# A change to a kernel

A Trainium2 kernel in raw Bass. Each change is traced through the code before it is run; then its result is given, and at the end why.

## The inputs

From the reference program:

~~~python
kernel_name = 'mk_cond_resid_d2_seqx_r2_b08f0a'
~~~

The reference program's inputs, by name, type and shape:

~~~text
x: float32 [128, 128, 512]
cond_1024: float32 [128, 512]
L0_cond_conv_b: float32 [512]
L0_cond_Wp: float32 [512, 128]
L0_cond_bp: float32 [128]
L0_cond_Ws: float32 [512, 64]
L0_cond_bs: float32 [64]
L0_cond_A_log: float32 [64]
L0_cond_dt_log: float32 [64]
L0_cond_Wo: float32 [64, 512]
L0_cond_bo: float32 [512]
L1_cond_Wx: float32 [512, 512]
L1_cond_Wh: float32 [512, 512]
L1_cond_b: float32 [512]
~~~

## The kernel

This version passes the check below.

~~~python
from contextlib import ExitStack
import concourse.bass as bass
from concourse import mybir
F32 = mybir.dt.float32
F32R = mybir.dt.float32r
U32 = mybir.dt.uint32
ALU = mybir.AluOpType
ACT = mybir.ActivationFunctionType
BATCH = 128
TIME = 128
D = 512
N = 64
P = 128
KC = D // P
RING = 4
CH = 8
PER_BANK = 4
BANKS = P // PER_BANK
G = 4
GROUPS = TIME // G
SOFT_SLOTS = 2
EARLY = 2
LAST = KC - 1
VECTORS = 2 * KC + 5
WP = 3 * N
SLOTS = 4
PAIRS = BANKS // 2
LAG = 2
LOAD = 2 * 16
DMA = 16
def wait(engine, sem, value):
    if not isinstance(value, int) or value > 0:
        engine.wait_ge(sem, value)
def build(nc, x_rev, x_dtb, hankel, h0_t, vectors, Wp, Ws, Wo, Wx, Wh, b, out):
    ctx = ExitStack()
    with ctx:
        def sb(stack, name, shape, dt=F32):
            return stack.enter_context(nc.sbuf_tensor(name, shape, dt))
        def sem(name):
            return ctx.enter_context(nc.semaphore(name))
        bank = [ctx.enter_context(nc.psum_tensor(f"bank{i}", [P, 512], F32)) for i in range(8)]
        CONV = bank[0:4]
        TURN, PROJ = bank[4:6], bank[6:8]
        LAST_TURN, LAST_PROJ = bank[0:2] + bank[7:8], bank[2:5]
        ZB, HB, XB, UB = bank[0:2], bank[2:4], bank[6:8] + bank[4:6], bank[5]
        FIRST_XB = (bank[6], bank[5], bank[6], bank[5])
        bc = sb(ctx, "bc", [P, TIME * BATCH])
        ident = sb(ctx, "ident", [P, P])
        wp_hi = sb(ctx, "wp_hi", [P, LAST, WP], F32R)
        with ExitStack() as unsplit_wp:
            wp_f = sb(unsplit_wp, "wp_f", [P, KC, WP])
        wp_lo = sb(ctx, "wp_lo", [P, LAST, WP], F32R)
        wp_last = sb(ctx, "wp_last", [P, WP])
        with ExitStack() as split:
            turned_hl = sb(split, "turned_hl", [P, 2, 2, 512], F32R)
        turned = sb(ctx, "turned", [P, SLOTS, 512])
        vec = sb(ctx, "vec", [P, VECTORS])
        bo_c, bp_c, bs_c, logs = vec[:, 0:KC], vec[:, KC:KC + 2], vec[0:N, KC + 2:KC + 3], vec[:, KC + 3:KC + 5]
        conv_b = vec[:, KC + 5:]
        rates = sb(ctx, "rates", [P, 4])
        rates_e = sb(ctx, "rates_e", [P, 2])
        ws_hl = sb(ctx, "ws_hl", [P, KC, 2 * N], F32R)
        wx_hi = sb(ctx, "wx_hi", [P, KC, D], F32R)
        wh_hi = sb(ctx, "wh_hi", [P, KC, D], F32R)
        hT_hi = sb(ctx, "hT_hi", [P, KC, BATCH], F32R)
        with ExitStack() as unsplit:
            wx_f = sb(unsplit, "wx_f", [P, KC, D])
            wh_f = sb(unsplit, "wh_f", [P, KC, D])
            h0_f = sb(unsplit, "h0_f", [P, KC, BATCH])
            wo_f = sb(unsplit, "wo_f", [P, D])
            ws_f = sb(unsplit, "ws_f", [P, KC, N])
        wx_lo = sb(ctx, "wx_lo", [P, KC, D], F32R)
        wh_lo = sb(ctx, "wh_lo", [P, KC, D], F32R)
        hT_lo = sb(ctx, "hT_lo", [P, KC, BATCH], F32R)
        wo_lo = sb(ctx, "wo_lo", [P, D], F32R)
        wo_hi = sb(ctx, "wo_hi", [P, D], F32R)
        soft_slots = sb(ctx, "soft_slots", [P, SOFT_SLOTS, 512])
        with ExitStack() as first:
            conv = sb(first, "conv", [P, P, P])
            ring = sb(first, "ring", [P, RING, 2, CH * P])
        x1_f1 = sb(ctx, "x1_f1", [P, KC, G, BATCH])
        u_lo = sb(ctx, "u_lo", [N, G * BATCH])
        u_sum = sb(ctx, "u_sum", [P, G * BATCH])
        v_f = sb(ctx, "v_f", [P, G, BATCH])
        s_f = sb(ctx, "s_f", [P, G, BATCH])
        y_f = sb(ctx, "y_f", [P, G * BATCH])
        y_hl = sb(ctx, "y_hl", [P, G * BATCH], F32R)
        x1_f0 = sb(ctx, "x1_f0", [P, KC, G, BATCH])
        x1_hi = sb(ctx, "x1_hi", [P, KC, G, BATCH], F32R)
        x_f1 = sb(ctx, "x_f1", [P, KC, G, BATCH])
        b_rows = sb(ctx, "b_rows", [P, D])
        z_f = sb(ctx, "z_f", [P, D])
        h_f = sb(ctx, "h_f", [P, D])
        c_f = sb(ctx, "c_f", [P, G * BATCH])
        with ExitStack() as gap:
            sb(gap, "gap", [P, 6, 512])
            x1_lo = sb(gap, "x1_lo", [P, KC, G, BATCH], F32R)
            x_f0 = sb(gap, "x_f0", [P, KC, G, BATCH])
            x_hi = sb(gap, "x_hi", [P, KC, G, BATCH], F32R)
            x_lo = sb(gap, "x_lo", [P, KC, G, BATCH], F32R)
        x_f, x1_f = (x_f0, x_f1), (x1_f0, x1_f1)
        def soft(q):
            return soft_slots[:, q if isinstance(q, int) and q < EARLY else 0]
        def rows_of_b(par):
            return slice(N, P) if par else slice(0, N)
        def rows_of_c(par):
            return rows_of_b(1 - par)
        def f(ap):
            return ap.bitcast(F32)
        def t_part(slot):
            return ring[:, slot, 0].rearrange("p (j l i) -> p j l i", j=CH // 2, i=2)
        def x_part(slot):
            return ring[:, slot, 1].rearrange("p (d b) -> p d b", d=CH)
        def conv_room(c, m):
            if c % 2 == 0:
                return conv[:, bass.ts(m, PER_BANK)]
            return conv[:, :, bass.ts(m, PER_BANK)]
        def conv_out(c, m):
            if c % 2 == 0:
                return CONV[m % 4][:].rearrange("p (d l) -> p d l", d=PER_BANK)
            return CONV[m % 4][:].rearrange("p (d l) -> p l d", d=PER_BANK)
        def conv_at(c, t):
            return conv[:, :, t] if c % 2 == 0 else conv[:, t]
        def turn_bank(c, m):
            return LAST_TURN[m % 3] if c == LAST else TURN[m % 2]
        def proj_bank(c, m):
            return LAST_PROJ[m % 3] if c == LAST else PROJ[m % 2]
        def turned_slot(c, m):
            return turned[:, (BANKS * c + m) % SLOTS]
        ring_loaded = [sem(f"ring_loaded{i}") for i in range(RING)]
        conv_done = sem("conv_done")
        conv_copied_act = sem("conv_copied_act")
        conv_copied_dve = sem("conv_copied_dve")
        turn_done = sem("turn_done")
        turn_copied = sem("turn_copied")
        turn_rest = sem("turn_rest")
        wp_ready = sem("wp_ready")
        wp_loaded = sem("wp_loaded")
        proj_done = sem("proj_done")
        proj_added = sem("proj_added")
        ident_zero = sem("ident_zero")
        ident_ready = sem("ident_ready")
        vec_loaded = sem("vec_loaded")
        ws_wo_loaded = sem("ws_wo_loaded")
        rate_step = sem("rate_step")
        rate_act = sem("rate_act")
        wo_scaled = sem("wo_scaled")
        wx_loaded = sem("wx_loaded")
        wh_loaded = sem("wh_loaded")
        h0_loaded = sem("h0_loaded")
        b_loaded = sem("b_loaded")
        pool_step = sem("pool_step")
        weights_ready = sem("weights_ready")
        abs_ready = sem("abs_ready")
        exp_ready = sem("exp_ready")
        ln_ready = sem("ln_ready")
        b_ready = sem("b_ready")
        x_loaded = [sem(f"x_loaded{i}") for i in range(2)]
        xhi_ready = sem("xhi_ready")
        xlo_ready = sem("xlo_ready")
        u_done = sem("u_done")
        ulo_ready = sem("ulo_ready")
        usum_ready = sem("usum_ready")
        c_ready = sem("c_ready")
        v_ready = sem("v_ready")
        s_ready = sem("s_ready")
        y_ready = sem("y_ready")
        yhi_ready = sem("yhi_ready")
        ylo_ready = sem("ylo_ready")
        wo_done = sem("wo_done")
        x1_ready = sem("x1_ready")
        x1hi_ready = sem("x1hi_ready")
        x1lo_ready = sem("x1lo_ready")
        z_done = sem("z_done")
        zsum_ready = sem("zsum_ready")
        h_ready = sem("h_ready")
        ht_done = sem("ht_done")
        hthi_ready = sem("hthi_ready")
        htlo_ready = sem("htlo_ready")
        out_ready = sem("out_ready")
        stored = [sem(f"stored{i}") for i in range(2)]
        def groups(engine, body):
            body(0, 0, True, False, EARLY)
            body(1, 1, True, False, EARLY)
            with engine.Fori(1, PAIRS - EARLY) as pair:
                body(2 * pair, 0, False, False, pair + EARLY)
                body(2 * pair + 1, 1, False, False, pair + EARLY)
            for g in range(GROUPS - 2 * EARLY, GROUPS):
                body(g, g % 2, False, g == GROUPS - 1, None)
        def toeplitz(n):
            return bass.AP(hankel.tensor, n * (CH // 2 * 4 * P), [[2, P], [4 * P, CH // 2], [1, 2 * TIME]])
        block = ctx.enter_context(nc.Block())
        @block.sync
        def _(sp):
            def load_ring(n, slot):
                sp.dma_start(ring[:, slot, 0].rearrange("p (j k) -> p j k", j=CH // 2), toeplitz(n)).then_inc(ring_loaded[slot], DMA)
                sp.dma_start(x_part(slot), x_rev[:, bass.ds(n * CH, CH), :]).then_inc(ring_loaded[slot], DMA)
            for n in range(RING):
                load_ring(n, n)
                if n == 1:
                    sp.dma_start(vec[:], vectors).then_inc(vec_loaded, DMA)
            sp.dma_start(wp_f[:], Wp.rearrange("(c p) n -> p c n", p=P)).then_inc(wp_loaded, DMA)
            for n in range(RING, D // CH):
                sp.wait_ge(conv_done, CH // PER_BANK * (n - RING + 1))
                load_ring(n, n % RING)
                if n == 20:
                    sp.dma_start(wo_f[0:N, :], Wo).then_inc(ws_wo_loaded, DMA)
                    sp.dma_start(ws_f[:], Ws.rearrange("(c p) n -> p c n", p=P)).then_inc(ws_wo_loaded, DMA)
                if n == 24:
                    sp.dma_start(wx_f[:], Wx.rearrange("(c p) n -> p c n", p=P)).then_inc(wx_loaded, DMA)
                if n == 28:
                    sp.dma_start(wh_f[:], Wh.rearrange("(c p) n -> p c n", p=P)).then_inc(wh_loaded, DMA)
                    sp.dma_start(h0_f[:], h0_t.rearrange("(c p) b -> p c b", p=P)).then_inc(h0_loaded, DMA)
            def load_x(g, slot):
                sp.dma_start(x_f[slot][:], x_dtb[:, bass.ds(g * G, G), :].rearrange("(c p) t b -> p c t b", p=P))\
                  .then_inc(x_loaded[slot], DMA)
            sp.wait_ge(conv_done, BANKS * KC - 4)
            load_x(0, 0)
            sp.wait_ge(turn_done, BANKS * LAST + 24)
            load_x(1, 1)
            sp.dma_start(b_rows[:], b.partition_broadcast(P)).then_inc(b_loaded, DMA)
            def stores_and_loads(g, par, first, last, q):
                if not (last or (isinstance(g, int) and g == GROUPS - 2)):
                    sp.wait_ge(x1_ready, KC * (g + 1))
                    load_x(g + 2, par)
                for s in range(0, G, 1 if last else G):
                    n = 1 if last else G
                    sp.wait_ge(out_ready, G * g + s + n)
                    sp.dma_start(out[:, bass.ds(g * G + s, n), :].rearrange("(c p) t b -> p c t b", p=P),
                                 x1_f[par][:, :, s:s + n]).then_inc(stored[par], DMA)
            groups(sp, stores_and_loads)
            sp.wait_ge(stored[0], DMA * (GROUPS // 2))
            sp.wait_ge(stored[1], DMA * (GROUPS // 2 - 1 + G))
        @block.gpsimd
        def _(pool):
            nc.gpsimd.memset(ident[:], 0.0).then_inc(ident_zero, 1)
            pool.wait_ge(ident_zero, 1)
            nc.gpsimd.affine_select(out=ident[:], in_=ident[:], compare_op=ALU.not_equal, fill=1.0, base=0,
                                    pattern=[[-1, P]], channel_multiplier=1).then_inc(ident_ready, 1)
            pool.wait_ge(wp_loaded, DMA)
            nc.gpsimd.tensor_copy(wp_hi[:], wp_f[:, 0:LAST]).then_inc(wp_ready, 1)
            pool.wait_ge(wp_ready, 1)
            nc.gpsimd.tensor_tensor(wp_lo[:], wp_f[:, 0:LAST], f(wp_hi[:]), ALU.subtract).then_inc(wp_ready, 1)
            pool.wait_ge(ws_wo_loaded, 2 * DMA)
            nc.gpsimd.tensor_copy(ws_hl[:, :, 0:N], ws_f[:]).then_inc(pool_step, 1)
            pool.wait_ge(pool_step, 1)
            nc.gpsimd.tensor_tensor(ws_hl[:, :, N:2 * N], ws_f[:], f(ws_hl[:, :, 0:N]), ALU.subtract)\
              .then_inc(weights_ready, 1)
            pool.wait_ge(wo_scaled, 2)
            pool.wait_ge(weights_ready, 1)
            nc.gpsimd.tensor_copy(wo_hi[:], wo_f[:]).then_inc(pool_step, 1)
            pool.wait_ge(pool_step, 2)
            nc.gpsimd.tensor_tensor(wo_lo[:], wo_f[:], f(wo_hi[:]), ALU.subtract).then_inc(weights_ready, 1)
            pool.wait_ge(wx_loaded, DMA)
            nc.gpsimd.tensor_copy(wx_hi[:], wx_f[:]).then_inc(pool_step, 1)
            pool.wait_ge(pool_step, 3)
            nc.gpsimd.tensor_tensor(wx_lo[:], wx_f[:], f(wx_hi[:]), ALU.subtract).then_inc(weights_ready, 1)
            pool.wait_ge(wh_loaded, DMA)
            nc.gpsimd.tensor_copy(wh_hi[:], wh_f[:]).then_inc(pool_step, 1)
            pool.wait_ge(pool_step, 4)
            nc.gpsimd.tensor_tensor(wh_lo[:], wh_f[:], f(wh_hi[:]), ALU.subtract).then_inc(weights_ready, 1)
            pool.wait_ge(h0_loaded, DMA)
            nc.gpsimd.tensor_copy(hT_hi[:], h0_f[:]).then_inc(hthi_ready, 1)
            pool.wait_ge(hthi_ready, 1)
            nc.gpsimd.tensor_tensor(hT_lo[:], h0_f[:], f(hT_hi[:]), ALU.subtract).then_inc(htlo_ready, 1)
            def split_x(g, par):
                pool.wait_ge(x_loaded[par], DMA)
                wait(pool, u_done, g)
                nc.gpsimd.tensor_copy(x_hi[:], x_f[par][:]).then_inc(xhi_ready, 1)
            def x_rest(g, par):
                pool.wait_ge(xhi_ready, g + 1)
                nc.gpsimd.tensor_tensor(x_lo[:], x_f[par][:], f(x_hi[:]), ALU.subtract).then_inc(xlo_ready, 1)
            def x1_rest(g, par, chunks=range(KC)):
                for c in chunks:
                    pool.wait_ge(x1hi_ready, KC * g + c + 1)
                    nc.gpsimd.tensor_tensor(x1_lo[:, c], x1_f[par][:, c], f(x1_hi[:, c]), ALU.subtract)\
                      .then_inc(x1lo_ready, 1)
            pool.wait_ge(conv_done, BANKS * KC - 2)
            split_x(0, 0)
            pool.wait_ge(conv_done, BANKS * KC)
            x_rest(0, 0)
            x1_rest(0, 0)
            split_x(1, 1)
            x_rest(1, 1)
            with pool.Fori(0, GROUPS // 2 - 1) as pair:
                for g, par in ((2 * pair + 1, 1), (2 * pair + 2, 0)):
                    x1_rest(g, par)
                    x_rest(g + 1, 1 - par)
            x1_rest(GROUPS - 1, 1)
        @block.scalar
        def _(act):
            nc.scalar.preload_act_table_set("natural_log_exp_and_others")
            act.wait_ge(rate_step, 1)
            nc.scalar.activation(rates_e[:], rates[:, 0:2], ACT.Exp).then_inc(rate_act, 1)
            act.wait_ge(rate_act, 1)
            nc.scalar.activation(rates[:, 2:4], rates_e[:], ACT.Ln, bias=1.0).then_inc(rate_act, 1)
            def copy_conv(c, m):
                act.wait_ge(conv_done, BANKS * c + m + 1)
                nc.scalar.copy(conv_room(c, m), conv_out(c, m))\
                  .then_inc(conv_copied_act, 1)
            def copy_turned(c, m):
                act.wait_ge(turn_done, BANKS * c + m + 1)
                out = turned_slot(c, m) if c == LAST else turned_hl[:, 0, m % 2]
                nc.scalar.activation(out, turn_bank(c, m)[:], ACT.Identity, bias=conv_b[:, c:c + 1])\
                  .then_inc(turn_copied, 1)
            act.wait_ge(vec_loaded, DMA)
            for m in range(0, BANKS, 2):
                copy_conv(0, m)
            for c in range(KC - 1):
                for m in range(BANKS):
                    copy_turned(c, m)
                    copy_conv(c + 1, m)
            nc.scalar.preload_act_table_set("exp_and_others")
            def u_copy(g):
                act.wait_ge(u_done, g + 1)
                nc.scalar.copy(u_lo[:], UB[N:P, :]).then_inc(ulo_ready, 1)
            def tanh_c(g, par):
                wait(act, y_ready, g)
                cols = bass.ds(g * (G * BATCH), G * BATCH)
                nc.scalar.activation(c_f[N:P, :], bc[rows_of_c(par), cols], ACT.Tanh).then_inc(c_ready, 1)
            def soft_exp(q):
                act.wait_ge(abs_ready, 2 * q + 2)
                nc.scalar.activation(soft(q), soft(q), ACT.Exp, scale=-1.0).then_inc(exp_ready, 1)
            def soft_ln(q):
                act.wait_ge(exp_ready, q + 1)
                nc.scalar.activation(soft(q), soft(q), ACT.Ln, bias=1.0).then_inc(ln_ready, 1)
            def split_x(g, par):
                act.wait_ge(x_loaded[par], DMA * ((g - par) // 2 + 1) if isinstance(g, int) else (g - par) * (DMA // 2) + DMA)
                wait(act, u_done, g)
                nc.scalar.copy(x_hi[:], x_f[par][:]).then_inc(xhi_ready, 1)
            def y_copy(g):
                act.wait_ge(y_ready, g + 1)
                wait(act, wo_done, KC * g)
                nc.scalar.copy(y_hl[N:P, :], y_f[N:P, :]).then_inc(yhi_ready, 1)
            def x1_copy(g, par, chunks=range(KC)):
                for c in chunks:
                    act.wait_ge(x1_ready, KC * g + c + 1)
                    nc.scalar.copy(x1_hi[:, c], x1_f[par][:, c]).then_inc(x1hi_ready, 1)
            for m in range(BANKS):
                copy_turned(LAST, m)
                if m == 3:
                    act.wait_ge(proj_added, BANKS * LAST + 1)
                    c_0 = bc[rows_of_c(0), 0:G * BATCH]
                    nc.scalar.activation(c_0, c_0, ACT.Tanh).then_inc(c_ready, 1)
                    nc.scalar.preload_act_table_set("natural_log_exp_and_others")
                if m in (5, 7):
                    soft_exp((m - 5) // 2)
                if m in (6, 8):
                    soft_ln((m - 6) // 2)
                if m == 8:
                    nc.scalar.preload_act_table_set("exp_and_others")
                if m == 9:
                    u_copy(0)
                if m == 15:
                    y_copy(0)
                if m in (20, 21, 24, 25):
                    x1_copy(0, 0, ((20, 21, 24, 25).index(m),))
            def steps(g, par, first, last, q):
                for s in range(G):
                    t = g * G + s
                    act.wait_ge(zsum_ready, t + 1)
                    nc.scalar.activation(h_f[:], z_f[:], ACT.Tanh).then_inc(h_ready, 1)
                    if s == 2 and not last:
                        y_copy(g + 1)
                    act.wait_ge(ht_done, t + 1)
                    nc.scalar.copy(hT_hi[:], HB[s % 2][:].rearrange("p (c b) -> p c b", c=KC)).then_inc(hthi_ready, 1)
                    if last:
                        continue
                    if q is not None and par == 0 and s == 3:
                        nc.scalar.preload_act_table_set("natural_log_exp_and_others")
                        soft_ln(q)
                        nc.scalar.preload_act_table_set("exp_and_others")
                    if s == 0:
                        u_copy(g + 1)
                        tanh_c(g + 1, 1 - par)
                        if q is not None and par == 0:
                            soft_exp(q)
                    if s == 2:
                        x1_copy(g + 1, 1 - par)
                    if s == 1 and not (isinstance(g, int) and g == GROUPS - 2):
                        split_x(g + 2, par)
            groups(act, steps)
        @block.vector
        def _(dve):
            dve.wait_ge(vec_loaded, DMA)
            nc.vector.scalar_tensor_tensor(out=rates[:, 0:2], in0=logs, scalar=-1.0, in1=logs, op0=ALU.mult, op1=ALU.min)\
              .then_inc(rate_step, 1)
            dve.wait_ge(rate_act, 2)
            nc.vector.scalar_tensor_tensor(out=rates_e[:], in0=logs, scalar=0.0, in1=rates[:, 2:4], op0=ALU.max, op1=ALU.add)\
              .then_inc(rate_step, 1)
            dve.wait_ge(rate_step, 2)
            nc.vector.tensor_tensor(rates[:, 0:1], rates_e[:, 0:1], rates_e[:, 1:2], ALU.mult).then_inc(rate_step, 1)
            dve.wait_ge(rate_step, 3)
            nc.vector.tensor_scalar(rates[:, 1:2], rates[:, 0:1], -1.0, 1.0, ALU.mult, ALU.add).then_inc(rate_step, 1)
            decay = rates[N:P, 1:2]
            def copy_conv(c, m):
                dve.wait_ge(conv_done, BANKS * c + m + 1)
                nc.vector.tensor_copy(conv_room(c, m), conv_out(c, m))\
                  .then_inc(conv_copied_dve, 1)
            def add_proj(c, m):
                dve.wait_ge(proj_done, BANKS * c + m + 1)
                cols = bass.ts(m, 512)
                if c == 0:
                    nc.vector.tensor_scalar(bc[:, cols], proj_bank(c, m)[:], bp_c[:, m % 2:m % 2 + 1], None, ALU.add)\
                      .then_inc(proj_added, 1)
                else:
                    nc.vector.tensor_tensor(bc[:, cols], proj_bank(c, m)[:], bc[:, cols], ALU.add).then_inc(proj_added, 1)
            def turn_rest_of(c, m):
                dve.wait_ge(turn_copied, BANKS * c + m + 1)
                nc.vector.scalar_tensor_tensor(out=turned_hl[:, 1, m % 2], in0=turn_bank(c, m)[:], scalar=conv_b[:, c:c + 1],
                                               in1=f(turned_hl[:, 0, m % 2]), op0=ALU.add, op1=ALU.subtract)\
                  .then_inc(turn_rest, 1)
            for m in range(1, BANKS, 2):
                copy_conv(0, m)
            for c in range(KC - 1):
                for m in range(BANKS):
                    turn_rest_of(c, m)
                    if m > 0:
                        add_proj(c, m - 1)
                add_proj(c, BANKS - 1)
                if c == 1:
                    dve.wait_ge(ws_wo_loaded, 2 * DMA)
                    nc.vector.tensor_scalar(wo_f[N:P, :], wo_f[0:N, :], rates_e[0:N, 1:2], None, ALU.mult)\
                      .then_inc(wo_scaled, 1)
                    dve.wait_ge(wo_scaled, 1)
                    nc.vector.tensor_scalar(wo_f[0:N, :], wo_f[0:N, :], rates_e[0:N, 1:2], None, ALU.mult)\
                      .then_inc(wo_scaled, 1)
            def soft_abs(q, par):
                rows = rows_of_b(par)
                nc.vector.tensor_scalar(soft(q)[rows, :].bitcast(U32), bc[rows, bass.ds((2 * q + par) * 512, 512)].bitcast(U32),
                                        0x7fffffff, None, ALU.bitwise_and).then_inc(abs_ready, 1)
            def soft_sum(q, par):
                dve.wait_ge(ln_ready, q + 1)
                rows = rows_of_b(par)
                v = bc[rows, bass.ds((2 * q + par) * 512, 512)]
                nc.vector.scalar_tensor_tensor(out=v, in0=v, scalar=0.0, in1=soft(q)[rows, :], op0=ALU.max, op1=ALU.add)\
                  .then_inc(b_ready, 1)
            def u_to_v(g, par):
                dve.wait_ge(ulo_ready, g + 1)
                rows = rows_of_b(par)
                nc.vector.scalar_tensor_tensor(out=u_sum[rows, :], in0=UB[0:N, :], scalar=bs_c, in1=u_lo[:],
                                               op0=ALU.add, op1=ALU.add).then_inc(usum_ready, 1)
                dve.wait_ge(usum_ready, g + 1)
                cols = bass.ds(g * (G * BATCH), G * BATCH)
                nc.vector.tensor_tensor(v_f[N:P].rearrange("p t b -> p (t b)"), u_sum[rows, :], bc[rows, cols], ALU.mult)\
                  .then_inc(v_ready, 1)
                dve.wait_ge(v_ready, g + 1)
            def state(g, s):
                if isinstance(g, int) and g == 0 and s == 0:
                    nc.vector.tensor_copy(s_f[N:P, 0], v_f[N:P, 0]).then_inc(s_ready, 1)
                else:
                    dve.wait_ge(s_ready, G * g + s)
                    nc.vector.scalar_tensor_tensor(out=s_f[N:P, s], in0=s_f[N:P, (s - 1) % G], scalar=decay,
                                                   in1=v_f[N:P, s], op0=ALU.mult, op1=ALU.add).then_inc(s_ready, 1)
            def state_to_y(g):
                dve.wait_ge(s_ready, G * (g + 1))
                dve.wait_ge(c_ready, g + 1)
                c = bc[rows_of_c(0), 0:G * BATCH] if isinstance(g, int) and g == 0 else c_f[N:P, :]
                nc.vector.tensor_tensor(y_f[N:P, :], s_f[N:P].rearrange("p t b -> p (t b)"), c, ALU.mult)\
                  .then_inc(y_ready, 1)
            def y_rest(g):
                dve.wait_ge(yhi_ready, g + 1)
                nc.vector.tensor_tensor(y_hl[0:N, :], y_f[N:P, :], f(y_hl[N:P, :]), ALU.subtract).then_inc(ylo_ready, 1)
            def x1_sum(g, par, chunks):
                if 0 in chunks:
                    if isinstance(g, int):
                        wait(dve, stored[par], DMA * ((g - par) // 2))
                    else:
                        dve.wait_ge(stored[par], (g - par) * (DMA // 2))
                banks = FIRST_XB if isinstance(g, int) and g == 0 else XB
                for c in chunks:
                    dve.wait_ge(wo_done, KC * g + c + 1)
                    nc.vector.scalar_tensor_tensor(out=x1_f[par][:, c].rearrange("p t b -> p (t b)"), in0=banks[c][:],
                                                   scalar=bo_c[:, c:c + 1],
                                                   in1=x_f[par][:, c].rearrange("p t b -> p (t b)"),
                                                   op0=ALU.add, op1=ALU.add).then_inc(x1_ready, 1)
            summed = {6: (0, 0), 7: (0, 1), 8: (1, 0), 10: (1, 1)}
            for m in range(BANKS):
                add_proj(LAST, m)
                if m < 2 * EARLY:
                    dve.wait_ge(proj_added, BANKS * LAST + m + 1)
                    soft_abs(m // 2, m % 2)
                if m in summed:
                    soft_sum(*summed[m])
                if m == 9:
                    dve.wait_ge(b_ready, 1)
                    u_to_v(0, 0)
                if m in (10, 11):
                    state(0, 2 * (m - 10))
                    state(0, 2 * (m - 10) + 1)
                if m == 12:
                    state_to_y(0)
                if m == 14:
                    y_rest(0)
                if m in (17, 18, 21, 22):
                    x1_sum(0, 0, ((17, 18, 21, 22).index(m),))
            dve.wait_ge(b_loaded, DMA)
            def steps(g, par, first, last, q):
                for s in range(G):
                    t = g * G + s
                    turned_h = HB[s % 2][:].rearrange("p (c b) -> p c b", c=KC)
                    dve.wait_ge(z_done, t + 1)
                    nc.vector.tensor_tensor(z_f[:], ZB[s % 2][:], b_rows[:], ALU.add).then_inc(zsum_ready, 1)
                    if s == 2 and not last:
                        y_rest(g + 1)
                    if q is not None and s == 0 and par == 0:
                        soft_abs(q, 0)
                        soft_abs(q, 1)
                    if q is not None and s < 2 and par == 1:
                        soft_sum(q, s)
                    dve.wait_ge(hthi_ready, t + 2)
                    nc.vector.tensor_tensor(hT_lo[:], turned_h, f(hT_hi[:]), ALU.subtract).then_inc(htlo_ready, 1)
                    if s == 2 and not last:
                        x1_sum(g + 1, 1 - par, range(0, 2))
                    nc.vector.tensor_tensor(x1_f[par][:, :, s, :], turned_h, x1_f[par][:, :, s, :], ALU.add)\
                      .then_inc(out_ready, 1)
                    if last:
                        continue
                    if s == 0:
                        u_to_v(g + 1, 1 - par)
                        state(g + 1, 0)
                        state(g + 1, 1)
                    if s == 1:
                        state(g + 1, 2)
                        state(g + 1, 3)
                        state_to_y(g + 1)
                    if s == 2:
                        x1_sum(g + 1, 1 - par, range(2, KC))
            groups(dve, steps)
        @block.tensor
        def _(pe):
            pe.wait_ge(ident_ready, 1)
            def convolution(c, m):
                for d in range(PER_BANK * m, PER_BANK * (m + 1)):
                    n = P // CH * c + d // CH
                    slot = n % RING
                    if d % CH == 0:
                        pe.wait_ge(ring_loaded[slot], LOAD * (n // RING + 1))
                    if d % PER_BANK == 0 and m >= 4:
                        if c > 0:
                            pe.wait_ge(conv_copied_act, BANKS // 2 + BANKS * (c - 1) + m - 3)
                        elif m % 2 == 0:
                            pe.wait_ge(conv_copied_act, (m - 4) // 2 + 1)
                        else:
                            pe.wait_ge(conv_copied_dve, (m - 4) // 2 + 1)
                    mm = nc.tensor.matmul(CONV[m % 4][:, bass.ts(d % PER_BANK, TIME)], x_part(slot)[:, d % CH],
                                          t_part(slot)[:, d % CH // 2, :, d % 2], start=True, stop=True)
                mm.then_inc(conv_done, 1)
            def turn(c, m):
                if m == 0:
                    pe.wait_ge(conv_copied_act, BANKS // 2 + BANKS * c)
                    pe.wait_ge(conv_copied_dve, BANKS // 2)
                if c == LAST:
                    pe.wait_ge(turn_copied, BANKS * c + m - 2)
                    if m == 2:
                        pe.wait_ge(proj_added, BANKS * c)
                wait(pe, turn_rest, min(BANKS * c + m - 1, BANKS * LAST))
                for i in range(PER_BANK):
                    mm = nc.tensor.transpose(turn_bank(c, m)[:, bass.ts(i, P)], conv_at(c, m * PER_BANK + i), ident[:])
                mm.then_inc(turn_done, 1)
            def project(c, n):
                out, cols = proj_bank(c, n)[:], slice(n % 2 * N, n % 2 * N + P)
                wait(pe, proj_added, BANKS * c + n - (2 if c == LAST else 1))
                if c == LAST:
                    pe.wait_ge(turn_copied, BANKS * c + n + 1)
                    nc.tensor.matmul(out, wp_f[:, c, cols], turned_slot(c, n), start=True, stop=True).then_inc(proj_done, 1)
                    return
                hi, lo = turned_hl[:, 0, n % 2], turned_hl[:, 1, n % 2]
                pe.wait_ge(turn_copied, BANKS * c + n + 1)
                nc.tensor.matmul(out, wp_hi[:, c, cols], hi, start=True, stop=False)
                nc.tensor.matmul(out, wp_lo[:, c, cols], hi, start=False, stop=False)
                pe.wait_ge(turn_rest, BANKS * c + n + 1)
                nc.tensor.matmul(out, wp_hi[:, c, cols], lo, start=False, stop=True).then_inc(proj_done, 1)
            for m in range(BANKS):
                convolution(0, m)
            pe.wait_ge(wp_loaded, DMA)
            pe.wait_ge(wp_ready, 2)
            for c in range(KC - 1):
                for m in range(BANKS):
                    turn(c, m)
                    convolution(c + 1, m)
                    if m > 0:
                        project(c, m - 1)
                project(c, BANKS - 1)
            def u_first(g):
                pe.wait_ge(xhi_ready, g + 1)
                wait(pe, x1_ready, KC * g)
                for k in range(KC):
                    nc.tensor.matmul(UB[:], ws_hl[:, k], x_hi[:, k], start=(k == 0), stop=False)
            def u_second(g):
                pe.wait_ge(xlo_ready, g + 1)
                for k in range(KC):
                    mm = nc.tensor.matmul(UB[:], ws_hl[:, k], x_lo[:, k], start=False, stop=(k == KC - 1))
                mm.then_inc(u_done, 1)
            def wo_product(g, banks, chunks):
                pe.wait_ge(yhi_ready, g + 1)
                pe.wait_ge(ylo_ready, g + 1)
                for c in chunks:
                    nc.tensor.matmul(banks[c][:], wo_hi[:, bass.ts(c, P)], y_hl[:], start=True, stop=False)
                    nc.tensor.matmul(banks[c][:], wo_lo[:, bass.ts(c, P)], y_hl[:], start=False, stop=True)\
                      .then_inc(wo_done, 1)
            def z_first(s, after=None):
                z = ZB[s % 2][:]
                for k in range(KC):
                    if after is not None:
                        pe.wait_ge(x1hi_ready, after + k + 1)
                    nc.tensor.matmul(z, x1_hi[:, k, s], wx_hi[:, k], start=(k == 0), stop=False)
                    nc.tensor.matmul(z, x1_hi[:, k, s], wx_lo[:, k], start=False, stop=False)
            def z_second(s, stop=False):
                z = ZB[s % 2][:]
                for k in range(KC):
                    mm = nc.tensor.matmul(z, x1_lo[:, k, s], wx_hi[:, k], start=False, stop=stop and k == KC - 1)
                return mm
            def z_recur(t, s, stop=True):
                z = ZB[s % 2][:]
                pe.wait_ge(hthi_ready, t + 1)
                for k in range(KC):
                    nc.tensor.matmul(z, hT_hi[:, k], wh_hi[:, k], start=False, stop=False)
                    nc.tensor.matmul(z, hT_hi[:, k], wh_lo[:, k], start=False, stop=False)
                pe.wait_ge(htlo_ready, t + 1)
                for k in range(KC):
                    mm = nc.tensor.matmul(z, hT_lo[:, k], wh_hi[:, k], start=False, stop=stop and k == KC - 1)
                return mm
            for m in range(BANKS + LAG):
                if m < BANKS:
                    turn(LAST, m)
                if m == 8:
                    pe.wait_ge(weights_ready, 2)
                    u_first(0)
                    u_second(0)
                if m >= LAG:
                    project(LAST, m - LAG)
                if m == 17:
                    wo_product(0, FIRST_XB, range(0, 2))
                if m == 21:
                    pe.wait_ge(x1_ready, 2)
                    wo_product(0, FIRST_XB, range(2, KC))
                if m == BANKS:
                    pe.wait_ge(weights_ready, 4)
                    pe.wait_ge(turn_copied, BANKS * KC)
                    z_first(0, after=0)
            z_recur(0, 0, stop=False)
            pe.wait_ge(x1lo_ready, KC)
            z_second(0, stop=True).then_inc(z_done, 1)
            def steps(g, par, first, last, q):
                for s in range(G):
                    t = g * G + s
                    end = last and s == G - 1
                    ahead = (s + 1) % G
                    if not end:
                        z_first(ahead, after=KC * (g + 1) if ahead == 0 else None)
                    pe.wait_ge(h_ready, t + 1)
                    for k in range(KC):
                        mm = nc.tensor.transpose(HB[s % 2][:, bass.ts(k, P)], h_f[:, bass.ts(k, P)], ident[:])
                    mm.then_inc(ht_done, 1)
                    if end:
                        continue
                    if s == 0 and not last:
                        if first and par == 0:
                            u_first(1)
                        u_second(g + 1)
                    if s == 3 and not (isinstance(g, int) and g == GROUPS - 2):
                        u_first(g + 2)
                    if ahead == 0:
                        pe.wait_ge(x1lo_ready, KC * (g + 2))
                    z_second(ahead)
                    if s == 2 and not last:
                        wo_product(g + 1, XB, range(KC))
                    z_recur(t + 1, ahead).then_inc(z_done, 1)
            groups(pe, steps)
def kernel(**inputs):
    import numpy as np
    import concourse.bacc as bacc
    from concourse.bass_utils import run_bass_kernel_spmd
    x = np.asarray(inputs["x"])
    cond = np.asarray(inputs["cond_1024"])
    zeros = np.zeros((D, TIME - 1), cond.dtype)
    Wp, bp, bo = (np.asarray(inputs[name]) for name in ("L0_cond_Wp", "L0_cond_bp", "L0_cond_bo"))
    other = np.r_[N:P, 0:N]
    def halves(a):
        return np.concatenate([a, a], axis=0)
    arrays = {
        "x_rev": x.transpose(1, 2, 0)[::-1],
        "x_dtb": x.transpose(2, 1, 0),
        "hankel": np.concatenate([zeros, cond[::-1].T, zeros[:, :1]], axis=1).reshape(D // 2, 2, 2 * P).swapaxes(1, 2),
        "h0_t": cond.T,
        "vectors": np.concatenate([bo.reshape(KC, P).T, np.stack([bp, bp[other]], axis=1),
                                   np.stack([halves(inputs[name]) for name in
                                             ("L0_cond_bs", "L0_cond_A_log", "L0_cond_dt_log")], axis=1),
                                   np.asarray(inputs["L0_cond_conv_b"]).reshape(KC, P).T], axis=1),
        "Wp": np.concatenate([Wp, Wp[:, 0:N]], axis=1),
        "Ws": inputs["L0_cond_Ws"],
        "Wo": inputs["L0_cond_Wo"],
        "Wx": inputs["L1_cond_Wx"],
        "Wh": inputs["L1_cond_Wh"],
        "b": inputs["L1_cond_b"],
    }
    arrays = {name: np.ascontiguousarray(a) for name, a in arrays.items()}
    nc = bacc.Bacc("TRN2", target_bir_lowering=False, num_devices=1, dynamic_dma_scratch_size=1024)
    args = {
        name: nc.dram_tensor(name, a.shape, mybir.dt.from_np(a.dtype), kind="ExternalInput").ap()
        for name, a in arrays.items()
    }
    out = nc.dram_tensor("out", (D, TIME, BATCH), F32, kind="ExternalOutput").ap()
    build(nc, **args, out=out)
    result = run_bass_kernel_spmd(nc, [arrays], core_ids=[0])
    return result.results[0]["out"].transpose(2, 1, 0)
~~~

## The check

Each version is built for the chip and then run in the instruction-level simulator with its race detector on. The run must end, and the outputs must be finite and agree with the reference within bounds. A version can fail by a data race, a semaphore race, a deadlock, NaN or inf, wrong values, a read of memory that it has not written, or a refusal by the build. The simulator fills memory that was never written with NaN and refuses most reads of bytes that still belong to an earlier tile. The race detector takes semaphore waits and drains, with what follows from them, as order. Queue order serves between TensorE's matmuls and transposes, except in the row-tile case below; on another engine it does not order a compute instruction's write after an earlier compute instruction's read, whatever the distance. It also counts as data races, when nothing orders them, two engines on one PSUM bank and 32-partition quadrant, reads included; two matmuls from different row tiles of one tiling mode into one bank and quadrant; and two Pool instructions in which different Q7 cores both read or both write the same 16 partitions, the cores being counted from each operand's start partition. A wait on an engine's compute instruction covers its earlier compute instructions. Most reads of SBUF or PSUM bytes last written under another tensor's name are refused, padding included.

## Change 1, to the kernel above

~~~diff
--- before.py
+++ after.py
@@ -13,6 +13,8 @@
 P = 128
 KC = D // P
 RING = 4
+SHIFTED = 20
+Q = P // 4
 CH = 8
 PER_BANK = 4
 BANKS = P // PER_BANK
@@ -26,7 +28,6 @@
 SLOTS = 4
 PAIRS = BANKS // 2
 LAG = 2
-LOAD = 2 * 16
 DMA = 16
 def wait(engine, sem, value):
     if not isinstance(value, int) or value > 0:
@@ -127,7 +128,11 @@
             return LAST_PROJ[m % 3] if c == LAST else PROJ[m % 2]
         def turned_slot(c, m):
             return turned[:, (BANKS * c + m) % SLOTS]
-        ring_loaded = [sem(f"ring_loaded{i}") for i in range(RING)]
+        t_loaded = [sem(f"t_loaded{i}") for i in range(RING)]
+        x_part_loaded = [sem(f"x_part_loaded{i}") for i in range(RING)]
+        t_zeroed = sem("t_zeroed")
+        shifted_pool = sem("shifted_pool")
+        shifted_dve = sem("shifted_dve")
         conv_done = sem("conv_done")
         conv_copied_act = sem("conv_copied_act")
         conv_copied_dve = sem("conv_copied_dve")
@@ -189,12 +194,22 @@
                 body(g, g % 2, False, g == GROUPS - 1, None)
         def toeplitz(n):
             return bass.AP(hankel.tensor, n * (CH // 2 * 4 * P), [[2, P], [4 * P, CH // 2], [1, 2 * TIME]])
+        def toeplitz_low(n):
+            return bass.AP(hankel.tensor, n * (CH // 2 * 4 * P) + 2 * (P - Q), [[2, Q], [4 * P, CH // 2], [1, 2 * TIME]])
+        def shift_to(slot, q):
+            return t_part(slot)[Q * q:Q * (q + 1), :, (3 - q) * Q:P]
+        def shift_from(slot, q):
+            return t_part(slot)[3 * Q:P, :, 0:(q + 1) * Q]
         block = ctx.enter_context(nc.Block())
         @block.sync
         def _(sp):
             def load_ring(n, slot):
-                sp.dma_start(ring[:, slot, 0].rearrange("p (j k) -> p j k", j=CH // 2), toeplitz(n)).then_inc(ring_loaded[slot], DMA)
-                sp.dma_start(x_part(slot), x_rev[:, bass.ds(n * CH, CH), :]).then_inc(ring_loaded[slot], DMA)
+                t_rows = ring[:, slot, 0].rearrange("p (j k) -> p j k", j=CH // 2)
+                if n < SHIFTED:
+                    sp.dma_start(t_rows[P - Q:P], toeplitz_low(n)).then_inc(t_loaded[slot], DMA)
+                else:
+                    sp.dma_start(t_rows, toeplitz(n)).then_inc(t_loaded[slot], DMA)
+                sp.dma_start(x_part(slot), x_rev[:, bass.ds(n * CH, CH), :]).then_inc(x_part_loaded[slot], DMA)
             for n in range(RING):
                 load_ring(n, n)
                 if n == 1:
@@ -237,10 +252,21 @@
             pool.wait_ge(ident_zero, 1)
             nc.gpsimd.affine_select(out=ident[:], in_=ident[:], compare_op=ALU.not_equal, fill=1.0, base=0,
                                     pattern=[[-1, P]], channel_multiplier=1).then_inc(ident_ready, 1)
-            pool.wait_ge(wp_loaded, DMA)
-            nc.gpsimd.tensor_copy(wp_hi[:], wp_f[:, 0:LAST]).then_inc(wp_ready, 1)
-            pool.wait_ge(wp_ready, 1)
-            nc.gpsimd.tensor_tensor(wp_lo[:], wp_f[:, 0:LAST], f(wp_hi[:]), ALU.subtract).then_inc(wp_ready, 1)
+            def shift(n):
+                slot = n % RING
+                if n < RING:
+                    pool.wait_ge(t_zeroed, n + 1)
+                pool.wait_ge(t_loaded[slot], DMA * (n // RING + 1))
+                for q in (2, 0):
+                    nc.gpsimd.tensor_copy(shift_to(slot, q), shift_from(slot, q)).then_inc(shifted_pool, 1)
+            for n in range(SHIFTED):
+                shift(n)
+                if n == 10:
+                    pool.wait_ge(wp_loaded, DMA)
+                    nc.gpsimd.tensor_copy(wp_hi[:], wp_f[:, 0:LAST]).then_inc(wp_ready, 1)
+                if n == 13:
+                    pool.wait_ge(wp_ready, 1)
+                    nc.gpsimd.tensor_tensor(wp_lo[:], wp_f[:, 0:LAST], f(wp_hi[:]), ALU.subtract).then_inc(wp_ready, 1)
             pool.wait_ge(ws_wo_loaded, 2 * DMA)
             nc.gpsimd.tensor_copy(ws_hl[:, :, 0:N], ws_f[:]).then_inc(pool_step, 1)
             pool.wait_ge(pool_step, 1)
@@ -382,6 +408,16 @@
             groups(act, steps)
         @block.vector
         def _(dve):
+            for slot in range(RING):
+                nc.vector.memset(t_part(slot)[0:3 * Q, :, 0:3 * Q], 0.0).then_inc(t_zeroed, 1)
+            def shift(n):
+                slot = n % RING
+                if n < RING:
+                    dve.wait_ge(t_zeroed, n + 1)
+                dve.wait_ge(t_loaded[slot], DMA * (n // RING + 1))
+                nc.vector.tensor_copy(shift_to(slot, 1), shift_from(slot, 1)).then_inc(shifted_dve, 1)
+            shift(0)
+            shift(1)
             dve.wait_ge(vec_loaded, DMA)
             nc.vector.scalar_tensor_tensor(out=rates[:, 0:2], in0=logs, scalar=-1.0, in1=logs, op0=ALU.mult, op1=ALU.min)\
               .then_inc(rate_step, 1)
@@ -411,7 +447,10 @@
                                                in1=f(turned_hl[:, 0, m % 2]), op0=ALU.add, op1=ALU.subtract)\
                   .then_inc(turn_rest, 1)
             for m in range(1, BANKS, 2):
+                shift(m // 2 + 2)
                 copy_conv(0, m)
+            for n in range(BANKS // 2 + 2, SHIFTED):
+                shift(n)
             for c in range(KC - 1):
                 for m in range(BANKS):
                     turn_rest_of(c, m)
@@ -535,7 +574,11 @@
                     n = P // CH * c + d // CH
                     slot = n % RING
                     if d % CH == 0:
-                        pe.wait_ge(ring_loaded[slot], LOAD * (n // RING + 1))
+                        pe.wait_ge(t_loaded[slot], DMA * (n // RING + 1))
+                        if n < SHIFTED:
+                            pe.wait_ge(shifted_pool, 2 * (n + 1))
+                            pe.wait_ge(shifted_dve, n + 1)
+                        pe.wait_ge(x_part_loaded[slot], DMA * (n // RING + 1))
                     if d % PER_BANK == 0 and m >= 4:
                         if c > 0:
                             pe.wait_ge(conv_copied_act, BANKS // 2 + BANKS * (c - 1) + m - 3)
~~~

### Trace

1. Hunks in order.
- Constants: `SHIFTED = 20`, `Q = 32`; `LOAD` removed.
- Semaphores: `ring_loaded` replaced by `t_loaded[4]`, `x_part_loaded[4]`, `t_zeroed`, `shifted_pool`, `shifted_dve`.
- Helpers: `toeplitz_low`, `shift_to`, `shift_from` on `t_part(slot)`, shape [128, 4, 128, 2].
- SP: for n < 20 only partitions 96:128 of the t half of `ring` are loaded; separate semaphores per half.
- Pool: 20 shifts, q = 2 then q = 0; the `wp_hi` and `wp_lo` splits move to after n = 10 and n = 13.
- DVE: four memsets of `ring`, `shift(0)`, `shift(1)` with q = 1.
- DVE: `shift(2..17)` interleaved with `copy_conv(0, m)`, then `shift(18)`, `shift(19)`.
- PE: new waits in `convolution`.

2. Values. `toeplitz(n)` gives partition p, column l, half i the element at offset 2(p + l) + i of the pair's row, so T[p, l] = H[p + l]. `toeplitz_low` adds offset 192 over 32 partitions: T[96 + r, l] = H[96 + r + l], the same data. `shift_to(slot, q)` writes partitions 32q + r, columns l from (3 − q)·32; the source column is l' = l − (3 − q)·32 at partition 96 + r, holding H[96 + r + l − 96 + 32q] = H[32q + r + l]. That matches. Column counts: q = 2 writes 32:128 from 0:96, q = 1 writes 64:128 from 0:64, q = 0 writes 96:128 from 0:32. The unwritten columns have p + l at most 32q + 31 + (3 − q)·32 − 1 = 126, and `zeros` covers H[0:127]. Zero is correct there.

3. Coverage of `ring`. The memset covers partitions 0:96, columns 0:96; columns 96:128 of those partitions are written by all three shifts. Partitions 96:128 come from the DMA. Nothing rewrites the zero triangle until n = 20, which loads all 128 partitions. Every byte PE reads is written under the name `ring`.

4. Memset against shifts and DMA. The memset and the low DMA touch disjoint partitions. Memset against shift overlaps (q = 2, columns 32:96; q = 1, columns 64:96): `pool.wait_ge(t_zeroed, n + 1)` and `dve.wait_ge(t_zeroed, n + 1)` order it for n < 4. `t_zeroed` has one incrementing engine. PE sees the zeros through `shifted_dve`.

5. DMA semaphores. Each of `t_loaded[slot]` and `x_part_loaded[slot]` takes one DMA of 16 per round. n = 0 waits 16, n = 9 waits 48 on slot 1, n = 63 waits 256 on slot 3. The next DMA on a slot follows `sp.wait_ge(conv_done, 2 * (n - 3))`: for n = 4 this is 2, banks m = 0, 1, which are chunk 0. PE reached those only after `shifted_pool` ≥ 2 and `shifted_dve` ≥ 1, so the Pool and DVE waits on 16 and their reads of partitions 96:128 precede the reload. For n = 23 the value 40 covers chunk 19 likewise. Shift writes of chunk n follow `t_loaded`, hence the PE reads of chunk n − 4.

6. Deadlock? DVE order: at m = 1 `shift(2)`, at m = 5 `shift(4)` (needs `conv_done` ≥ 2), at m = 31 `shift(17)` (needs `conv_done` ≥ 28). PE's bank m of c = 0 needs chunk m // 2 and, for odd m, DVE's copy of m − 4. `copy_conv(0, m)` needs chunk (m − 1)/2, shifted two iterations earlier. `shift(17)` needs banks up to 27, which need copy 23, already issued. `shift(18)` needs 30 and `shift(19)` needs 32, all within c = 0; bank 31 needs copy 27. Pool: after n = 10 it waits `wp_loaded`, issued by SP before its loop. `shift(16..19)` on Pool need at most `conv_done` ≥ 32, and PE's `wp_ready` ≥ 2 wait comes after c = 0 and is met after n = 13. The rates chain on DVE follows `shift(1)` and needs only `vec_loaded` and ACT. No cycle exists.

7. Counts. `shifted_pool` reaches 2(n + 1) after chunk n, 40 at the end; `shifted_dve` reaches 20. PE waits n = 16c + d // 8 < 20, so c = 0 fully and c = 1 for d < 32. They agree.

8. Neighbours on Pool. The two copies in `for q in (2, 0)` have no wait between them. Their sources are `t_part(slot)[96:128, :, 0:96]` and `[96:128, :, 0:32]`: both start at partition 96 and span 32 partitions. Counted from the operand's start partition, partitions 96:112 are read by the first core and 112:128 by the second in both instructions. The same core reads the same 16 partitions, so the both-read rule is not met. Their outputs start at 64 and at 0; counted from each start, the first core writes 64:80 in one and 0:16 in the other. Different partitions, so the both-write rule is not met either. Across chunks the pattern repeats identically: q = 2 always writes 64:96, q = 0 always 0:32.

9. The moved splits. Does a full-width Pool instruction collide with a shift? `tensor_copy(wp_hi[:], wp_f[:, 0:LAST])` follows `shift(10)` with only `pool.wait_ge(wp_loaded, DMA)` between. It starts at partition 0 and spans 128, so core 6 reads partitions 96:112 and core 4 writes 64:80. The shifts read 96:112 with core 0 and, for q = 2, write 64:80 with core 0. Different cores both read, and both write, the same 16 partitions. The check's rule is stated on partitions, not bytes, so the different tensors `ring` and `wp_f` do not exempt it. The Trainium skill, GPSIMD Engine Reference, states that consecutive Pool instructions are no barrier between Q7 cores.

10. Is any order present? `wp_loaded` comes from a DMA issued before SP's loop and carries no Pool history. The latest wait Pool has passed is `t_loaded[2]` ≥ 48, which follows `conv_done` ≥ 14, covering shifts up to chunk 6. Shifts 7 to 10 are unordered against the `wp_hi` copy. An earlier pair exists: `affine_select` on `ident[:]` reads and writes 128 partitions, core 6 reading 96:112 and core 4 writing 64:80, and increments `ident_ready`, which Pool never waits on. `shift(0)` waits only on `t_zeroed` and `t_loaded[0]`, neither downstream of `ident_ready`. So the very first shift already meets the rule.

11. Remaining. `wp_lo` keeps `pool.wait_ge(wp_ready, 1)`. DVE's q = 1 copy reads partitions 96:128 into 32:64 with one SBUF input, fp32, no overlap. No SBUF growth; seven more semaphores net.

12. Weighing. Values, coverage, counts and liveness close in steps 2 to 7. Steps 9 and 10 leave Pool pairs with different cores on the same 16 partitions and no ordering wait, on every schedule: `affine_select` against `shift(0)` first, then shifts against the `wp_hi` copy. The remaining doubt is whether the detector also requires overlapping bytes, in which case the version would pass. The forecast is a data race on Pool.

Verdict before the run: it fails with a data race (chance of passing: 30 in 100).

### Result

The version failed with a data race.

~~~text
RaceCondition: Serialization hazard (Pool instruction with Q7 core 6 reading SBUF partitions 96-111 then Pool instruction with Q7 core 0 reading SBUF partitions 96-111): the earlier instruction is Pool instruction #7 and engine Pool is only synchronized with Pool instructions through #5 when the current instruction issues; two Q7 cores both reading, or both writing, the same 16 SBUF partitions at the same time can corrupt data and hang the Pool engine (seen on trn2 hardware). Make the Pool engine wait for the earlier instruction's completion before it issues the current one.
Earlier instruction:
I-335 :  PL TensorScalarAffineSelect out=[dt.float32@ident_set:[[128, 128], [1, 128]]] in=[R[Pool_val_1065353216_336], dt.float32@ident_set:[[128, 128], [1, 128]]] base=0 pattern=[[-1, 128]] channel_multiplier=1 compare_op=AluOpType.not_equal fill_value=nan  update:S[ident_ready]++1
Current instruction:
I-340 :  PL TensorCopy wait:S[t_loaded0]>=16 out=[dt.float32@ring_set+524352:[[8192, 32], [256, 4], [1, 192]]] in=[dt.float32@ring_set+786432:[[8192, 32], [256, 4], [1, 192]]]  update:S[shifted_pool]++1
~~~

## Trying a fix

Steps 9 and 10 found it: I-335 is `affine_select`, core 6 on partitions 96-111; I-340 is `shift(0)`, core 0; Pool is synchronized only through #5, not #7. Completion waits are needed wherever full-width and shift instructions alternate, including around `wp_hi`, `wp_lo` and before `ws_hl`.

~~~diff
--- before.py
+++ after.py
@@ -260,12 +260,17 @@
                 for q in (2, 0):
                     nc.gpsimd.tensor_copy(shift_to(slot, q), shift_from(slot, q)).then_inc(shifted_pool, 1)
+            pool.wait_ge(ident_ready, 1)
             for n in range(SHIFTED):
                 shift(n)
                 if n == 10:
                     pool.wait_ge(wp_loaded, DMA)
+                    pool.wait_ge(shifted_pool, 2 * (n + 1))
                     nc.gpsimd.tensor_copy(wp_hi[:], wp_f[:, 0:LAST]).then_inc(wp_ready, 1)
+                    pool.wait_ge(wp_ready, 1)
                 if n == 13:
-                    pool.wait_ge(wp_ready, 1)
+                    pool.wait_ge(shifted_pool, 2 * (n + 1))
                     nc.gpsimd.tensor_tensor(wp_lo[:], wp_f[:, 0:LAST], f(wp_hi[:]), ALU.subtract).then_inc(wp_ready, 1)
+                    pool.wait_ge(wp_ready, 2)
+            pool.wait_ge(shifted_pool, 2 * SHIFTED)
             pool.wait_ge(ws_wo_loaded, 2 * DMA)
             nc.gpsimd.tensor_copy(ws_hl[:, :, 0:N], ws_f[:]).then_inc(pool_step, 1)
~~~

Every switch between full-width Pool work and shifts now has a completion wait: `ident_ready` at 1, `shifted_pool` at 22, 28 and 40, and `wp_ready` at 1 and 2. Each count is reached by Pool instructions already issued, so no cycle is added. Two shifts use the same core for any shared partitions. The remaining risk is a second fault elsewhere in the change, such as the zero triangle or a ring reload; steps 2 to 7 of the trace recount cleanly. Chance of passing: 88 in 100.

The patched version passed the check.

The run confirms that the patched version passes the check; it was not run on a chip. The patch cures the fault with completion waits at each switch between full-width and shift instructions, and keeps all 20 shifts. It gives up the overlap between Q7 cores at those switches. The six waits were tested together, so no single one is proven necessary by the run.

## Why change 1 failed

The message and the check give the rule: two Pool instructions in which different Q7 cores both read, or both write, the same 16 partitions must be ordered by a wait that establishes the earlier one's completion, directly or through what follows from it, or by a drain, whether or not they share bytes.

The kernel before the change also had no Pool wait on `ident_ready`. There every Pool operand started at partition 0, so each partition kept its core.

The message says that this pattern can corrupt data and hang the Pool engine on trn2.

The trace in hindsight. Step 10 decided it: it named the first pair that the run then reported. The result settles the doubt of step 12: `ident` and `ring` are different tensors, so overlapping bytes are not required. The pairs around the `wp_hi` copy, of which step 10 named shifts 7 to 10, were reported by no run, because the first pair stopped the check and the patched version orders them. The pass of the patched version agrees with the values, counts and liveness of steps 2 to 7.

To carry over. When a change adds or moves a Pool instruction, or takes away an order between two of them, count the cores from each operand's start partition and compare with the Pool instructions before and after it, even on other tensors. Each pair in which different cores both read, or both write, the same 16 partitions needs order: a Pool wait on the completion of the earlier one or of a Pool compute instruction issued after it, a wait on something that itself follows from that completion, or a drain.
